# Both layer-norm applications moved from the vector engine to the scalar engine as a scale-and-bias activation, with the bias computed on GpSimd

A Trainium2 kernel in raw Bass, reviewed for correctness before it was run.

## The reference

~~~python
import numpy as np
import jax
import jax.numpy as jnp
def _softmax(x, axis=-1):
    return jax.nn.softmax(x, axis=axis)
def _gelu(x):
    return jax.nn.gelu(x, approximate=True)
def _silu(x):
    return jax.nn.silu(x)
def _sigmoid(x):
    return jax.nn.sigmoid(x)
def _layernorm(x, axis=-1, eps=1e-05):
    m = jnp.mean(x, axis=axis, keepdims=True)
    v = jnp.var(x, axis=axis, keepdims=True)
    return (x - m) / jnp.sqrt(v + eps)
def _scatter_add(tgt, idx, src, axis=0):
    return tgt.at[idx].add(src)
def _segment_sum(src, seg, n):
    return jax.ops.segment_sum(src, seg, n)
kernel_name = 'mk_xattn_ffn_d1_seqx_r8_46d9ff'
def setup_inputs(seed: int=0):
    np.random.seed(seed)
    _w = jnp.asarray
    def _rec_inputs():
        import jax
        import jax.numpy as jnp
        _rk = jax.random.key(seed)
        x = 2.818e-05 + 1 * jax.random.normal(jax.random.fold_in(_rk, 1), (64, 64, 128), jnp.float32)
        _lenS = 64 - jax.random.randint(jax.random.fold_in(_rk, 7), (64,), 0, max(1, 64 // 4) + 1, jnp.int32)
        _lenS2 = 64 - jax.random.randint(jax.random.fold_in(_rk, 8), (64,), 0, max(1, 64 // 4) + 1, jnp.int32)
        _ctx_2048P = jax.random.normal(jax.random.fold_in(_rk, 11), (64, 16, 256), jnp.float32)
        _ctx_2048c = jax.random.dirichlet(jax.random.fold_in(_rk, 511), 0.3 * jnp.ones((16,), jnp.float32), (64, 64))
        _ctx_2048t = jnp.einsum('bsk,bkd->bsd', _ctx_2048c, _ctx_2048P)
        _ctx_2048t = _ctx_2048t * jax.lax.rsqrt(jnp.mean(jnp.square(_ctx_2048t)) + 1e-12) * 0.953939
        ctx_2048 = -0.000125008 + 0.999885 * (_ctx_2048t + 0.3 * jax.random.normal(jax.random.fold_in(_rk, 611), (64, 64, 256), jnp.float32))
        _validS = jnp.arange(64)[None, :] < _lenS[:, None]
        _validS2 = jnp.arange(64)[None, :] < _lenS2[:, None]
        _causal = jnp.tril(jnp.ones((64, 64), dtype=bool))
        mask_BxS2_fk1 = jnp.where(jnp.broadcast_to(_validS2[:, :], (64, 64)), 1.0, 0.0).astype(jnp.float32)
        return (x, ctx_2048, mask_BxS2_fk1)
    x, ctx_2048, mask_BxS2_fk1 = _rec_inputs()
    def _L0_xattn_setup():
        import jax, jax.numpy as jnp
        import numpy as np
        B, S, T = (32, 64, 64)
        SRC_SIZE, TGT_SIZE, OUT_SIZE, NUM_HEAD = (256, 128, 128, 8)
        HEAD_DIM = OUT_SIZE // NUM_HEAD
        key = jax.random.key(seed)
        ks = jax.random.split(key, 12)
        src = jax.random.normal(ks[0], (B, S, SRC_SIZE), dtype=jnp.float32)
        tgt = jax.random.normal(ks[1], (B, T, TGT_SIZE), dtype=jnp.float32)
        src_mask = (jax.random.uniform(ks[2], (B, S)) > 0.3).astype(jnp.float32)
        src_mask = src_mask.at[:, 0].set(1.0)
        tgt_mask = (jax.random.uniform(ks[3], (B, T)) > 0.3).astype(jnp.float32)
        tgt_mask = tgt_mask.at[:, 0].set(1.0)
        def lin(k, out_f, in_f):
            return jax.random.normal(k, (out_f, in_f), dtype=jnp.float32) / np.sqrt(in_f)
        W_src = lin(ks[4], 2 * OUT_SIZE, SRC_SIZE)
        b_src = jnp.zeros((2 * OUT_SIZE,), jnp.float32)
        W_tgt = lin(ks[5], OUT_SIZE, TGT_SIZE)
        b_tgt = jnp.zeros((OUT_SIZE,), jnp.float32)
        W_out = lin(ks[6], OUT_SIZE, OUT_SIZE + TGT_SIZE)
        b_out = jnp.zeros((OUT_SIZE,), jnp.float32)
        return {'src': src, 'tgt': tgt, 'src_mask': src_mask, 'tgt_mask': tgt_mask, 'W_src': W_src, 'b_src': b_src, 'W_tgt': W_tgt, 'b_tgt': b_tgt, 'W_out': W_out, 'b_out': b_out}
    _L0_xattn_all = _L0_xattn_setup()
    _L0_xattn_in = {k: v for k, v in _L0_xattn_all.items() if k in ('W_src', 'b_src', 'W_tgt', 'b_tgt', 'W_out', 'b_out')}
    del _L0_xattn_all
    def _L0_ffn_setup():
        import jax, jax.numpy as jnp
        import numpy as np
        BLOCK = 16
        _GRID = jnp.array([0.0, 0.5, 1.0, 1.5, 2.0, 3.0, 4.0, 6.0], dtype=jnp.float32)
        _MID = jnp.array([0.25, 0.75, 1.25, 1.75, 2.5, 3.5, 5.0], dtype=jnp.float32)
        def fp4_quant_dequant(x):
            shape = x.shape
            xb = x.reshape(shape[:-1] + (shape[-1] // BLOCK, BLOCK))
            scale = jnp.max(jnp.abs(xb), axis=-1, keepdims=True) / 6.0
            scale = jnp.maximum(scale, jnp.float32(1e-12))
            xn = xb / scale
            idx = jnp.searchsorted(_MID, jnp.abs(xn))
            q = _GRID[idx] * jnp.sign(xn) * scale
            return q.reshape(shape)
        def fp4_linear(x, w):
            xq = fp4_quant_dequant(x)
            wq = fp4_quant_dequant(w)
            return jnp.einsum('bsk,nk->bsn', xq, wq)
        key = jax.random.key(seed)
        k1, k2, k3, k4 = jax.random.split(key, 4)
        H, I = (128, 352)
        x = jax.random.normal(k1, (4, 512, H), dtype=jnp.float32)
        w_gate = jax.random.normal(k2, (I, H), dtype=jnp.float32) * 0.02
        w_up = jax.random.normal(k3, (I, H), dtype=jnp.float32) * 0.02
        w_down = jax.random.normal(k4, (H, I), dtype=jnp.float32) * 0.02
        return {'x': x, 'w_gate': w_gate, 'w_up': w_up, 'w_down': w_down}
    _L0_ffn_all = _L0_ffn_setup()
    _L0_ffn_in = {k: v for k, v in _L0_ffn_all.items() if k in ('w_gate', 'w_up', 'w_down')}
    del _L0_ffn_all
    return {'x': x, 'ctx_2048': ctx_2048, 'mask_BxS2_fk1': mask_BxS2_fk1, 'L0_xattn_W_src': _L0_xattn_in['W_src'], 'L0_xattn_b_src': _L0_xattn_in['b_src'], 'L0_xattn_W_tgt': _L0_xattn_in['W_tgt'], 'L0_xattn_b_tgt': _L0_xattn_in['b_tgt'], 'L0_xattn_W_out': _L0_xattn_in['W_out'], 'L0_xattn_b_out': _L0_xattn_in['b_out'], 'L0_ffn_w_gate': _L0_ffn_in['w_gate'], 'L0_ffn_w_up': _L0_ffn_in['w_up'], 'L0_ffn_w_down': _L0_ffn_in['w_down']}
def reference(x, ctx_2048, mask_BxS2_fk1, L0_xattn_W_src, L0_xattn_b_src, L0_xattn_W_tgt, L0_xattn_b_tgt, L0_xattn_W_out, L0_xattn_b_out, L0_ffn_w_gate, L0_ffn_w_up, L0_ffn_w_down):
    import jax
    import jax.numpy as jnp
    def _L0_xattn_ref(src, tgt, src_mask, tgt_mask, W_src, b_src, W_tgt, b_tgt, W_out, b_out):
        import jax, jax.numpy as jnp
        import numpy as np
        B, S, T = (32, 64, 64)
        SRC_SIZE, TGT_SIZE, OUT_SIZE, NUM_HEAD = (256, 128, 128, 8)
        HEAD_DIM = OUT_SIZE // NUM_HEAD
        b, s, _ = src.shape
        t = tgt.shape[1]
        src_trans = jnp.einsum('bsf,of->bso', src, W_src) + b_src
        tgt_trans = jnp.einsum('btf,of->bto', tgt, W_tgt) + b_tgt
        src_trans = src_trans * src_mask[:, :, None]
        tgt_trans = tgt_trans * tgt_mask[:, :, None]
        src_key, src_val = jnp.split(src_trans, 2, axis=2)
        k = src_key.reshape(b, s, NUM_HEAD, HEAD_DIM)
        v = src_val.reshape(b, s, NUM_HEAD, HEAD_DIM)
        q = tgt_trans.reshape(b, t, NUM_HEAD, HEAD_DIM)
        scores = jnp.einsum('bthd,bshd->bhts', q, k) / np.sqrt(HEAD_DIM)
        scores = jnp.where(src_mask[:, None, None, :] == 0, -jnp.inf, scores)
        attn = jax.nn.softmax(scores, axis=-1)
        tgt_update = jnp.einsum('bhts,bshd->bthd', attn, v).reshape(b, t, OUT_SIZE)
        cat_tgt = jnp.concatenate([tgt, tgt_update], axis=2)
        return jnp.einsum('btf,of->bto', cat_tgt, W_out) + b_out
    def _L0_ffn_ref(x, w_gate, w_up, w_down):
        import jax, jax.numpy as jnp
        import numpy as np
        BLOCK = 16
        _GRID = jnp.array([0.0, 0.5, 1.0, 1.5, 2.0, 3.0, 4.0, 6.0], dtype=jnp.float32)
        _MID = jnp.array([0.25, 0.75, 1.25, 1.75, 2.5, 3.5, 5.0], dtype=jnp.float32)
        def fp4_quant_dequant(x):
            shape = x.shape
            xb = x.reshape(shape[:-1] + (shape[-1] // BLOCK, BLOCK))
            scale = jnp.max(jnp.abs(xb), axis=-1, keepdims=True) / 6.0
            scale = jnp.maximum(scale, jnp.float32(1e-12))
            xn = xb / scale
            idx = jnp.searchsorted(_MID, jnp.abs(xn))
            q = _GRID[idx] * jnp.sign(xn) * scale
            return q.reshape(shape)
        def fp4_linear(x, w):
            xq = fp4_quant_dequant(x)
            wq = fp4_quant_dequant(w)
            return jnp.einsum('bsk,nk->bsn', xq, wq)
        gate = fp4_linear(x, w_gate)
        y = fp4_linear(x, w_up)
        h = jax.nn.silu(gate) * y
        return fp4_linear(h, w_down)
    x = x + _L0_xattn_ref(ctx_2048, _layernorm(x, axis=-1), mask_BxS2_fk1, mask_BxS2_fk1, L0_xattn_W_src, L0_xattn_b_src, L0_xattn_W_tgt, L0_xattn_b_tgt, L0_xattn_W_out, L0_xattn_b_out)
    x = x + _L0_ffn_ref(_layernorm(x, axis=-1), L0_ffn_w_gate, L0_ffn_w_up, L0_ffn_w_down)
    return x
_drawn_inputs = setup_inputs
def setup_inputs(seed=0):
    import zlib
    import numpy as np
    out = dict(_drawn_inputs(seed))
    spreads = {'L0_xattn_b_src': (0.0, 0.1), 'L0_xattn_b_tgt': (0.0, 0.645), 'L0_xattn_b_out': (0.0, 0.1)}
    factors = {'L0_ffn_w_gate': 7.428, 'L0_ffn_w_up': 7.264, 'L0_ffn_w_down': 7.328}
    for name, (base, spread) in spreads.items():
        noise = np.random.default_rng([zlib.crc32(name.encode()), seed]).standard_normal(out[name].shape)
        drawn = base * np.exp(spread * noise) if base else spread * noise
        out[name] = jnp.asarray(drawn.astype(out[name].dtype))
    for name, factor in factors.items():
        out[name] = (out[name] * factor).astype(out[name].dtype)
    return out
~~~

## The kernel before

This version passed the check below.

Parts that the change does not touch are left out, as marked.

~~~python
from contextlib import ExitStack
import concourse.bass as bass
from concourse import mybir
F32 = mybir.dt.float32
BF16 = mybir.dt.bfloat16
ALU = mybir.AluOpType
ACT = mybir.ActivationFunctionType
AX = mybir.AxisListType
P = 128
B, S, D = 64, 64, 128
C = 256
I = 352
H, HD = 8, 16
BLK = 16
TILES = 4
GT = TILES * P
NG = B * S // GT
PAIRS = H // 2
IP = 384
NB_X, NB_H = D // BLK, I // BLK
WP = 88
WR = I // WP
WBLK = 2 * WR * NB_X
WALL = WBLK + IP // BLK
EPS = 1e-5
BIG = 1e30
FLOOR = 1.0 + 2.0 ** -20
MAGIC = 2.0 ** 22
SIXTH_UP = (1.0 + 2.0 ** -22) / 6.0
TINY, TINY_UP = 1e-12, 1e-12 * (1.0 + 2.0 ** -22)
def past(value):
    return not isinstance(value, int) or value > 0
def run_steps(eng, step, after=(None, None)):
    for k in range(2):
        step(k // 2, k % 2)
# ... lines 36 to 42 left out
def run_lagged(eng, step, after_first):
# ... lines 44 to 47 left out
    with eng.Fori(1, NG // 2 - 1) as h:
        step(h, 1)
        step(h + 1, 0)
    for k in range(NG - 1, NG + 2):
        step(k // 2, k % 2)
def on(g):
    return not isinstance(g, int) or 0 <= g < NG
def xattn_ffn(nc, x, ctxT, mask, mask_rows, WsT, bkvq, WtT, WoT, bo, wg, wu, wd, out):
    with ExitStack() as ctx:
        def sb(name, shape, dt=F32):
            return ctx.enter_context(nc.sbuf_tensor(name, shape, dt))
        def bank(name):
            return ctx.enter_context(nc.psum_tensor(name, [P, 512], F32))
        def sem(name):
            return ctx.enter_context(nc.semaphore(name))
        def sems(name, n=2):
            return [sem(f"{name}{i}") for i in range(n)]
        ident = sb("ident", [P, P])
        neg_ident = sb("neg_ident", [P, P], BF16)
        sel = sb("sel", [2, 2, S], BF16)
        minus_half = sb("minus_half", [P, TILES])
        wsT = sb("wsT", [P, 2, 2 * D])
        wtT = sb("wtT", [P, D])
# ... lines 71 to 75 left out
        guT = sb("guT", [P, 2, I])
        wdT = sb("wdT", [P, 3, D])
        x_all = sb("x_all", [P, NG * TILES, D])
        xq_all = sb("xq_all", [P, NG * TILES, D])
        cT = [sb(f"cT{s}", [P, 2, GT]) for s in range(2)]
        mask_bc = [sb(f"mask_bc{s}", [P, GT]) for s in range(2)]
        mask_b = [sb(f"mask_b{s}", [2, TILES, S]) for s in range(2)]
        neg_mask = [sb(f"neg_mask{s}", [2, TILES, S], BF16) for s in range(2)]
        st1, mv1 = sb("st1", [P, TILES, 6]), sb("mv1", [P, TILES, 2])
        ve1, rs1 = sb("ve1", [P, TILES]), sb("rs1", [P, TILES])
        xn = sb("xn", [P, TILES, D])
        xnT = [sb(f"xnT{s}", [P, GT]) for s in range(2)]
        q_m = [sb(f"q_m{s}", [P, GT]) for s in range(2)]
        kf = [sb(f"kf{s}", [P, GT]) for s in range(2)]
        k_bd = [sb(f"k_bd{s}", [P, H, GT]) for s in range(2)]
        val = [sb(f"val{s}", [P, TILES, 2, PAIRS, 2 * HD]) for s in range(2)]
        mx = [sb(f"mx{i}", [P, H], BF16) for i in range(2)]
        prob = [sb(f"prob{j}", [P, H * S]) for j in range(TILES)]
        den = [sb(f"den{i}", [P, H]) for i in range(2)]
        rden = [sb(f"rden{i}", [P, H]) for i in range(2)]
        probT = [sb(f"probT{i}", [P, PAIRS, P]) for i in range(2)]
        updT = sb("updT", [P, GT])
        st2, mv2 = sb("st2", [P, TILES, 6]), sb("mv2", [P, TILES, 2])
        ve2, rs2 = sb("ve2", [P, TILES]), sb("rs2", [P, TILES])
        xn2 = sb("xn2", [P, TILES * NB_X, BLK])
        am2, sc2, up2, iv2 = (sb(n, [P, TILES * NB_X]) for n in ("am2", "sc2", "up2", "iv2"))
        y2, a2, u2, r2 = (sb(n, [P, TILES * NB_X, BLK]) for n in ("y2", "a2", "u2", "r2"))
        xqs = [sb(f"xqs{s}", [P, TILES, D]) for s in range(2)]
        xqT = [sb(f"xqT{s}", [P, GT]) for s in range(2)]
        sg = [sb(f"sg{i}", [P, I]) for i in range(2)]
        hh = [sb(f"hh{i}", [P, I]) for i in range(2)]
        amh, uph = sb("amh", [P, NB_H]), sb("uph", [P, NB_H])
        sch = [sb(f"sch{j}", [P, NB_H]) for j in range(TILES)]
# ... lines 109 to 122 left out
        g_bank, u_bank, ht_bank, t_bank, d_bank = banks[0:2], banks[2:4], banks[4:6], banks[6], banks[7]
        held = {n: sem(f"held_{n}") for n in ("sp", "pool", "dve")}
        ld_w, ld_fw, ld_x, ld_c, ld_m = sem("ld_w"), sem("ld_fw"), sems("ld_x"), sems("ld_c"), sems("ld_m")
        mv_k, ld_q, out_d = sems("mv_k"), sems("ld_q"), sems("out_d")
        c_zero, c_id, k_zero, v_zero = (sem(n) for n in ("c_zero", "c_id", "k_zero", "v_zero"))
        fw_zero, w_zero, w_t, w_sb = (sem(n) for n in ("fw_zero", "w_zero", "w_t", "w_sb"))
        wam_ok, wup_ok, wiv_ok, wy_ok, wa_ok, wu_ok, wr_ok, wq_ok = (
            sem(n) for n in ("wam_ok", "wup_ok", "wiv_ok", "wy_ok", "wa_ok", "wu_ok", "wr_ok", "wq_ok"))
        pe_xnT, pe_k, pe_q, pe_v, pe_ox = (sem(n) for n in ("pe_xnT", "pe_k", "pe_q", "pe_v", "pe_ox"))
        pe_sb, pe_mx, pe_pt, pe_av, pe_ou = (sem(n) for n in ("pe_sb", "pe_mx", "pe_pt", "pe_av", "pe_ou"))
        stat1, aggr1, var1, rstd1, xn_ok, xb_ok, nm_ok = (
            sem(n) for n in ("stat1", "aggr1", "var1", "rstd1", "xn_ok", "xb_ok", "nm_ok"))
        xnT_sb, kf_ok, qm_ok, v_sb, x1_ok = (sem(n) for n in ("xnT_sb", "kf_ok", "qm_ok", "v_sb", "x1_ok"))
        mx_ok, den_ok, p_ok, rd_ok, pn_ok, pT_sb, updT_sb, x2_ok = (
            sem(n) for n in ("mx_ok", "den_ok", "p_ok", "rd_ok", "pn_ok", "pT_sb", "updT_sb", "x2_ok"))
        stat2, aggr2, var2, rstd2, xn2_ok, am2_ok, sc2_ok, up2_ok, iv2_ok, y2_ok, a2_ok, u2_ok, r2_ok, xq_ok = (
            sem(n) for n in ("stat2", "aggr2", "var2", "rstd2", "xn2_ok", "am2_ok", "sc2_ok", "up2_ok",
                             "iv2_ok", "y2_ok", "a2_ok", "u2_ok", "r2_ok", "xq_ok"))
        pe_T, pe_gu, pe_hT, pe_dn = (sem(n) for n in ("pe_T", "pe_gu", "pe_hT", "pe_dn"))
        xqT_sb, sg_ok, h_ok, amh_ok, sch_ok, uph_ok, ivh_ok, yh_ok = (
            sem(n) for n in ("xqT_sb", "sg_ok", "h_ok", "amh_ok", "sch_ok", "uph_ok", "ivh_ok", "yh_ok"))
        ah_ok, uh_ok, rh_ok, hq_ok, hT_sb, yo_ok = (
            sem(n) for n in ("ah_ok", "uh_ok", "rh_ok", "hq_ok", "hT_sb", "yo_ok"))
        x_tiles = x.rearrange("(n p) d -> p n d", p=P)
        out_tiles = out.rearrange("(n p) d -> p n d", p=P)
        cT_halves = ctxT.rearrange("(c p) t -> p c t", p=P)
        mask_tiles = mask.rearrange("(n b) s -> b n s", b=2)
        def tiles(g, n=TILES, j=0):
            return bass.ds(g * TILES + j, n)
        block = ctx.enter_context(nc.Block())
        @block.sync
        def _(sp):
            def load(h, par):
                g, s = h * 2 + par, par
                if past(g - 1):
                    sp.wait_ge(xn_ok, g - 1)
                    sp.sem_inc(held["sp"], 1)
                sp.dma_start(x_all[:, tiles(g), :], x_tiles[:, tiles(g), :]).then_inc(ld_x[s], 16)
                if past(g - 1):
                    sp.wait_ge(pe_v, g - 1)
                    sp.sem_inc(held["sp"], 1)
                if past(g - 1):
                    sp.wait_ge(pe_k, g - 1)
                    sp.sem_inc(held["sp"], 1)
                sp.dma_start(cT[s][:, :, :], cT_halves[:, :, bass.ds(g * GT, GT)]).then_inc(ld_c[s], 16)
                if past(g - 1):
# ... lines 169 to 173 left out
                sp.dma_start(mask_bc[s][:, :],
                             mask_rows[:, bass.ds(g * GT, GT)].to_broadcast([P, GT])).then_inc(ld_m[s], 16)
                sp.dma_start(mask_b[s][:, :, :], mask_tiles[:, tiles(g), :]).then_inc(ld_m[s], 16)
            def spread_k(h, par):
                g, s = h * 2 + par, par
# ... lines 179 to 185 left out
                for i in range(H):
                    sp.dma_start(k_bd[s][HD * i:HD * (i + 1), i, :], kf[s][HD * i:HD * (i + 1), :]).then_inc(mv_k[s], 16)
            def ld(dst, src, s):
                sp.dma_start(dst, src).then_inc(s, 16)
            for s in range(2):
                sp.sem_inc(out_d[s], 16)
# ... lines 192 to 209 left out
            def xq_load(h, par):
# ... lines 211 to 213 left out
                if past(g - 1):
                    sp.wait_ge(pe_T, g - 1)
                    sp.sem_inc(held["sp"], 1)
                sp.dma_start(xqs[s][:, :, :], xq_all[:, tiles(g), :]).then_inc(ld_q[s], 16)
            def store(h, par):
                g, s = h * 2 + par, par
                sp.wait_ge(yo_ok, g + 1)
                sp.sem_inc(held["sp"], 1)
                sp.dma_start(out_tiles[:, tiles(g), :], y_out[s][:, :, :]).then_inc(out_d[s], 16)
            for k in range(4):
                xq_load(k // 2, k % 2)
            with sp.Fori(2, NG // 2) as h:
                for par in range(2):
                    xq_load(h, par)
                    store(h - 2, par)
            for k in range(NG - 4, NG):
                store(k // 2, k % 2)
            for s in range(2):
                sp.wait_ge(out_d[s], 16 * (NG // 2) + 16)
        @block.gpsimd
        def _(pool):
            pool.sem_inc(y2_ok, 1)
            pool.sem_inc(xq_ok, 1)
            nc.gpsimd.memset(ident[:, :], 0.0).then_inc(c_zero, 1)
            nc.gpsimd.memset(neg_ident[:, :], 0.0).then_inc(c_zero, 1)
            nc.gpsimd.memset(sel[:, :, :], 0.0).then_inc(c_zero, 1)
            nc.gpsimd.memset(minus_half[:, :], -0.5).then_inc(c_zero, 1)
            pool.wait_ge(c_zero, 4)
            nc.gpsimd.affine_select(out=ident[:, :], in_=ident[:, :], compare_op=ALU.not_equal, fill=1.0,
                                    base=0, pattern=[[-1, P]], channel_multiplier=1).then_inc(c_id, 1)
            nc.gpsimd.affine_select(out=neg_ident[:, :], in_=neg_ident[:, :], compare_op=ALU.not_equal, fill=-1.0,
                                    base=0, pattern=[[-1, P]], channel_multiplier=1).then_inc(c_id, 1)
            nc.gpsimd.affine_select(out=sel[:, :, :], in_=sel[:, :, :], compare_op=ALU.not_equal, fill=1.0,
                                    base=0, pattern=[[-1, 2], [0, S]], channel_multiplier=1).then_inc(c_id, 1)
            def rstd(var_sem, var, ok, res, g):
                pool.wait_ge(var_sem, g + 1)
                nc.gpsimd.tensor_tensor(res[:, :], var[:, :], minus_half[:, :], ALU.pow).then_inc(ok, 1)
            def add_bias(g):
                pool.wait_ge(ld_w, 16 * 5)
                pool.wait_ge(xn_ok, g + 1)
                xs = x_all[:, tiles(g), :]
                nc.gpsimd.tensor_tensor(xs, xs, b_out[:, :, :].to_broadcast([P, TILES, D]), ALU.add).then_inc(xb_ok, 1)
            def mask_rows_of(h, par):
                g, s = h * 2 + par, par
                pool.wait_ge(ld_m[s], (h + 1) * 32)
                if past((g - 1) * TILES):
                    pool.wait_ge(pe_sb, (g - 1) * TILES)
                pool.sem_inc(held["pool"], 1)
                nc.gpsimd.tensor_scalar(neg_mask[s][:, :, :], mask_b[s][:, :, :], BIG, -BIG,
                                        ALU.mult, ALU.add).then_inc(nm_ok, 1)
            def y_of(g):
                pool.wait_ge(iv2_ok, g + 1)
                if past(g):
                    pool.wait_ge(r2_ok, g + 1)
                nc.gpsimd.tensor_tensor(y2[:, :, :], xn2[:, :, :],
                                        iv2[:, :].unsqueeze(2).to_broadcast([P, TILES * NB_X, BLK]),
                                        ALU.mult).then_inc(y2_ok, 1)
            def xq_of(g):
                pool.wait_ge(r2_ok, g + 2)
                nc.gpsimd.tensor_tensor(xq_all[:, tiles(g), :].rearrange("p t (n k) -> p (t n) k", k=BLK),
                                        r2[:, :, :],
                                        sc2[:, :].unsqueeze(2).to_broadcast([P, TILES * NB_X, BLK]),
                                        ALU.mult).then_inc(xq_ok, 1)
            def normalise_probs(n, j):
                pool.wait_ge(rd_ok, n + 1)
                p3 = prob[j][:, :].rearrange("p (h s) -> p h s", h=H)
                nc.gpsimd.tensor_tensor(p3, p3, rden[j % 2][:, :].unsqueeze(2).to_broadcast([P, H, S]),
                                        ALU.mult).then_inc(pn_ok, 1)
            def attn_step(h, par):
                g1 = h * 2 + par
                g2, g4 = g1 - 1, g1 - 3
                for j in range(TILES):
                    if lagged(g2, g2 * TILES + j - 1):
                        normalise_probs(g2 * TILES + j - 1, (j - 1) % TILES)
                    if j == 0 and on(g4):
                        rstd(var2, ve2, rstd2, rs2, g4)
                    if j == 1 and on(g1 + 1):
                        rstd(var1, ve1, rstd1, rs1, g1 + 1)
                    if j == 1 and on(g1):
                        mask_rows_of(h, par)
                    if j == 2 and on(g4):
                        y_of(g4)
                    if j == 3 and on(g1 + 1):
                        add_bias(g1 + 1)
                    if j == 3 and on(g4):
                        xq_of(g4)
            def weights_y():
                pool.wait_ge(wiv_ok, 1)
                nc.gpsimd.tensor_tensor(wq_y[:, :, :], w_all[:, :, :],
                                        wq_iv[:, :].unsqueeze(2).to_broadcast([P, WALL, BLK]), ALU.mult).then_inc(wy_ok, 1)
            def weights_scaled():
                pool.wait_ge(wr_ok, 1)
                nc.gpsimd.tensor_tensor(w_all[:, :, :], wq_r[:, :, :],
                                        wq_nsc[:, :].unsqueeze(2).to_broadcast([P, WALL, BLK]), ALU.mult).then_inc(wq_ok, 1)
            rstd(var1, ve1, rstd1, rs1, 0)
            nc.gpsimd.memset(k_bd[0][:, H // 2:H, :], 0.0).then_inc(k_zero, 1)
            for s in range(2):
                nc.gpsimd.memset(val[s][:, :, :, :, :], 0.0).then_inc(v_zero, 1)
            weights_y()
            add_bias(0)
            nc.gpsimd.memset(k_bd[1][:, :, :], 0.0).then_inc(k_zero, 1)
            for i in range(2):
                nc.gpsimd.memset(hq[i][:, I:IP], 0.0).then_inc(fw_zero, 1)
            run_lagged(pool, attn_step, weights_scaled)
            rstd(var2, ve2, rstd2, rs2, NG - 1)
            def y_tile(n, i):
                pool.wait_ge(ivh_ok, n + 1)
                if past(n - 1):
                    pool.wait_ge(rh_ok, n - 1)
                nc.gpsimd.tensor_tensor(yh[i][:, :].rearrange("p (n k) -> p n k", k=BLK),
                                        hh[i][:, :].rearrange("p (n k) -> p n k", k=BLK),
                                        ivh[i][:, :].unsqueeze(2).to_broadcast([P, NB_H, BLK]),
                                        ALU.mult).then_inc(yh_ok, 1)
            def hq_tile(n, j):
                i = j % 2
                pool.wait_ge(rh_ok, n + 1)
                if past(n - 1):
                    pool.wait_ge(pe_hT, n - 1)
                nc.gpsimd.tensor_tensor(hq[i][:, 0:I].rearrange("p (n k) -> p n k", k=BLK),
                                        rh[i][:, :].rearrange("p (n k) -> p n k", k=BLK),
                                        sch[j][:, :].unsqueeze(2).to_broadcast([P, NB_H, BLK]),
                                        ALU.mult).then_inc(hq_ok, 1)
            def ffn_step(h, par):
                g = h * 2 + par
                for j in range(TILES):
# ... lines 339 to 341 left out
                    if on(g):
                        y_tile(n, j % 2)
            run_steps(pool, ffn_step, (lambda: y_of(NG - 1), lambda: xq_of(NG - 1)))
        @block.scalar
        def _(act):
            def xnT_evac(g, s):
                act.wait_ge(pe_xnT, g + 1)
                if past(g - 1):
                    act.wait_ge(pe_ox, g - 1)
                nc.scalar.copy(xnT[s][:, :], w0[:, :]).then_inc(xnT_sb, 1)
            def k_evac(g, h, s):
                act.wait_ge(ld_w, 16 * 5)
                act.wait_ge(pe_k, g + 1)
                if past(h):
                    act.wait_ge(mv_k[s], 16 * H * h)
                nc.scalar.activation(kf[s][:, :], w1[:, :], ACT.Identity, bias=b_k).then_inc(kf_ok, 1)
            def v_evac(g, s):
                act.wait_ge(pe_v, g + 1)
# ... lines 360 to 368 left out
            def exp(n, j):
                act.wait_ge(pe_mx, n + 1)
                if past(n - 3):
                    act.wait_ge(pe_pt, n - 3)
                nc.scalar.activation(prob[j][:, :], sb_bank[j % 2][:, :], ACT.Exp, scale=float(HD) ** -0.5).then_inc(p_ok, 1)
            def updT_evac(g, s):
                act.wait_ge(pe_av, (g + 1) * TILES)
                if past(g):
                    act.wait_ge(pe_ou, g + 1)
                nc.scalar.activation(updT[:, :], av_bank[s][:, :], ACT.Identity, bias=b_v).then_inc(updT_sb, 1)
            def probT_evac(n, i):
                act.wait_ge(pe_pt, n + 1)
                if past(n - 1):
                    act.wait_ge(pe_av, n - 1)
                nc.scalar.copy(probT[i][:, :, :].rearrange("p a t -> p (a t)"), pt_bank[i][:, :]).then_inc(pT_sb, 1)
            def y2_abs(g):
                act.wait_ge(y2_ok, g + 2)
                if past(g):
                    act.wait_ge(r2_ok, g + 1)
                nc.scalar.activation(a2[:, :, :], y2[:, :, :], ACT.Abs, scale=MAGIC).then_inc(a2_ok, 1)
            def weights_abs():
                act.wait_ge(wy_ok, 1)
                nc.scalar.activation(wq_a[:, :, :], wq_y[:, :, :], ACT.Abs, scale=MAGIC).then_inc(wa_ok, 1)
            def weight_evac(c):
                act.wait_ge(w_t, c + 1)
# ... lines 394 to 396 left out
                    nc.scalar.copy(wdT[:, :, :].rearrange("p c n -> p (c n)"), w0[:, 0:IP]).then_inc(w_sb, 1)
            act.dma_start(wsT[:, :, :], WsT.rearrange("(c p) o -> p c o", p=P)).then_inc(ld_w, 16)
            act.dma_start(b_kvq[:, :], bkvq).then_inc(ld_w, 16)
            act.dma_start(wtT[:, :], WtT).then_inc(ld_w, 16)
            act.wait_ge(w_zero, 2)
            for r, w in ((0, wg), (1, wu)):
                act.dma_start(w_all[0:WP, r * WBLK // 2:(r + 1) * WBLK // 2, :].rearrange("p (r n) k -> p r (n k)", r=WR),
                              w.rearrange("(r p) k -> p r k", p=WP)).then_inc(ld_fw, 16)
            act.dma_start(w_all[:, WBLK:WBLK + NB_H, :].rearrange("p n k -> p (n k)"), wd).then_inc(ld_fw, 16)
            act.wait_ge(c_zero, 4)
            nc.scalar.activation(warm[:, :], minus_half[:, :], ACT.Exp)
            def attn_step(h, par):
                g1 = h * 2 + par
                g2, g3, g4 = g1 - 1, g1 - 2, g1 - 3
                for j in range(TILES):
                    if lagged(g2, g2 * TILES + j - 2):
                        probT_evac(g2 * TILES + j - 2, j % 2)
                    if on(g1) and j == 0:
                        xnT_evac(g1, par)
                    if on(g3) and j == 2:
                        updT_evac(g3, par)
                    if on(g2):
                        exp(g2 * TILES + j, j)
                    if on(g1) and j == 0:
                        k_evac(g1, h, par)
                    if on(g1) and j == 2:
                        v_evac(g1, par)
                    if on(g4) and j == 2:
                        y2_abs(g4)
                    if isinstance(g1, int) and g1 == NG and j < 3:
                        weight_evac(j)
            run_lagged(act, attn_step, weights_abs)
            nc.scalar.activation(warm[:, :], minus_half[:, :], ACT.Silu)
            def xqT_evac(g, s):
                act.wait_ge(pe_T, g + 1)
                if past((g - 1) * TILES):
                    act.wait_ge(pe_gu, (g - 1) * TILES)
                nc.scalar.copy(xqT[s][:, :], t_bank[:, :]).then_inc(xqT_sb, 1)
            def silu(n, i):
                act.wait_ge(pe_gu, n + 1)
                if past(n - 1):
                    act.wait_ge(h_ok, n - 1)
                nc.scalar.activation(sg[i][:, :], g_bank[i][:, 0:I], ACT.Silu).then_inc(sg_ok, 1)
            def h_abs(n, i):
                act.wait_ge(yh_ok, n + 1)
                if past(n - 1):
                    act.wait_ge(rh_ok, n - 1)
                nc.scalar.activation(ah[i][:, :], yh[i][:, :], ACT.Abs, scale=MAGIC).then_inc(ah_ok, 1)
            def hT_evac(n, i):
                act.wait_ge(pe_hT, n + 1)
# ... lines 447 to 450 left out
            def ffn_step(h, par):
                g = h * 2 + par
                for j in range(TILES):
# ... lines 454 to 458 left out
                    if lagged(g, n - 1):
                        h_abs(n - 1, (j - 1) % 2)
                    if j == 1 and on(g + 1):
                        xqT_evac(g + 1, 1 - par)
            for k in range(2):
                ffn_step(0, k)
            y2_abs(NG - 1)
            with act.Fori(1, NG // 2 - 1) as h:
                for par in range(2):
                    ffn_step(h, par)
            for k in range(NG - 2, NG + 1):
                ffn_step(k // 2, k % 2)
        @block.vector
        def _(dve):
            dve.sem_inc(x2_ok, 1)
            dve.sem_inc(r2_ok, 1)
            nc.vector.memset(w_all[64:P, 0:WBLK, :], 0.0).then_inc(w_zero, 1)
            nc.vector.memset(w_all[:, WBLK + NB_H:WALL, :], 0.0).then_inc(w_zero, 1)
            nc.vector.memset(k_bd[0][:, 0:H // 2, :], 0.0).then_inc(k_zero, 1)
            def stats(g, st, ok):
                dve.sem_inc(held["dve"], 1)
                for j in range(TILES):
                    last = nc.vector.bn_stats(st[:, j, :], x_all[:, tiles(g, 1, j), :].rearrange("p a d -> p (a d)"))
                last.then_inc(ok, 1)
            def aggregate(g, st, mv, ve, st_ok, ag_ok, ok):
                dve.wait_ge(st_ok, g + 1)
                dve.sem_inc(held["dve"], 1)
                for j in range(TILES):
                    last = nc.vector.bn_aggr(mv[:, j, :], st[:, j, :])
                last.then_inc(ag_ok, 1)
                dve.wait_ge(ag_ok, g + 1)
                nc.vector.tensor_scalar(ve[:, :], mv[:, :, 1], EPS, None, ALU.add).then_inc(ok, 1)
            def normalise(g, mv, rs, rs_ok, dst, ok):
                dve.wait_ge(rs_ok, g + 1)
                for j in range(TILES):
                    last = nc.vector.tensor_scalar(dst(j), x_all[:, tiles(g, 1, j), :].rearrange("p a d -> p (a d)"),
                                                   mv[:, j, 0:1], rs[:, j:j + 1], ALU.subtract, ALU.mult)
                last.then_inc(ok, 1)
            def s0_stats(h, par):
                g = h * 2 + par
                dve.wait_ge(ld_x[par], (h + 1) * 16)
                stats(g, st1, stat1)
                aggregate(g, st1, mv1, ve1, stat1, aggr1, var1)
            def s0_apply(g):
                if past(g):
                    dve.wait_ge(pe_xnT, g)
                normalise(g, mv1, rs1, rstd1, lambda j: xn[:, j, :], xn_ok)
            def q_masked(g, h, s):
                dve.wait_ge(pe_q, g + 1)
                dve.wait_ge(ld_m[s], (h + 1) * 32)
                if past((g - 1) * TILES):
                    dve.wait_ge(pe_sb, (g - 1) * TILES)
                nc.vector.scalar_tensor_tensor(out=q_m[s][:, :], in0=w0[:, :], scalar=b_q,
                                               in1=mask_bc[s][:, :], op0=ALU.add, op1=ALU.mult).then_inc(qm_ok, 1)
            def x1_add(g):
                dve.wait_ge(pe_ox, g + 1)
                dve.wait_ge(xb_ok, g + 1)
                xs = x_all[:, tiles(g), :]
                nc.vector.tensor_tensor(xs, w0[:, :].rearrange("p (t d) -> p t d", t=TILES), xs, ALU.add).then_inc(x1_ok, 1)
            def x2_add(g):
                dve.wait_ge(pe_ou, g + 2)
                dve.wait_ge(x1_ok, g + 1)
                xs = x_all[:, tiles(g), :]
                nc.vector.tensor_tensor(xs, w1[:, :].rearrange("p (t d) -> p t d", t=TILES), xs, ALU.add).then_inc(x2_ok, 1)
            def row_max(n, i):
# ... lines 524 to 529 left out
                i = j % 2
                dve.wait_ge(p_ok, n + 1)
                nc.vector.tensor_reduce(den[i][:, :], prob[j][:, :].rearrange("p (h s) -> p h s", h=H),
                                        AX.X, ALU.add).then_inc(den_ok, 1)
                dve.wait_ge(den_ok, n + 1)
                if past(n - 1):
                    dve.wait_ge(pn_ok, n - 1)
                nc.vector.reciprocal(rden[i][:, :], den[i][:, :]).then_inc(rd_ok, 1)
            def s3_scale(g):
                if past(g):
                    dve.wait_ge(y2_ok, g + 1)
                normalise(g, mv2, rs2, rstd2,
                          lambda j: xn2[:, j * NB_X:(j + 1) * NB_X, :].rearrange("p n k -> p (n k)"), xn2_ok)
                dve.wait_ge(xn2_ok, g + 1)
                nc.vector.tensor_reduce(am2[:, :], xn2[:, :, :], AX.X, ALU.max,
                                        apply_absolute_value=True).then_inc(am2_ok, 1)
                dve.wait_ge(am2_ok, g + 1)
                if past(g):
                    dve.wait_ge(xq_ok, g + 1)
                nc.vector.tensor_scalar(up2[:, :], am2[:, :], SIXTH_UP, TINY_UP, ALU.mult, ALU.max).then_inc(up2_ok, 1)
                nc.vector.tensor_scalar(sc2[:, :], am2[:, :], -1.0 / 6.0, -TINY, ALU.mult, ALU.min).then_inc(sc2_ok, 1)
                dve.wait_ge(up2_ok, g + 1)
                nc.vector.reciprocal(iv2[:, :], up2[:, :]).then_inc(iv2_ok, 1)
            def s3_round(g):
# ... lines 554 to 561 left out
                nc.vector.scalar_tensor_tensor(out=r2[:, :, :], in0=a2[:, :, :], scalar=FLOOR * MAGIC, in1=u2[:, :, :],
                                               op0=ALU.max, op1=ALU.subtract).then_inc(r2_ok, 1)
            def weights_scales():
                dve.wait_ge(ld_fw, 16 * 3)
# ... lines 566 to 568 left out
                dve.wait_ge(wam_ok, 1)
                nc.vector.tensor_scalar(wq_up[:, :], wq_am[:, :], SIXTH_UP, TINY_UP, ALU.mult, ALU.max).then_inc(wup_ok, 1)
                nc.vector.tensor_scalar(wq_nsc[:, :], wq_am[:, :], -1.0 / 6.0, -TINY, ALU.mult, ALU.min)
                dve.wait_ge(wup_ok, 1)
                nc.vector.reciprocal(wq_iv[:, :], wq_up[:, :]).then_inc(wiv_ok, 1)
            def weights_round():
                dve.wait_ge(wa_ok, 1)
                nc.vector.scalar_tensor_tensor(out=wq_u[:, :, :], in0=wq_a[:, :, :], scalar=FLOOR * MAGIC,
                                               in1=wq_y[:, :, :], op0=ALU.max, op1=ALU.add).then_inc(wu_ok, 1)
                dve.wait_ge(wu_ok, 1)
                nc.vector.scalar_tensor_tensor(out=wq_r[:, :, :], in0=wq_a[:, :, :], scalar=FLOOR * MAGIC,
                                               in1=wq_u[:, :, :], op0=ALU.max, op1=ALU.subtract).then_inc(wr_ok, 1)
            s0_stats(0, 0)
            s0_apply(0)
            weights_scales()
            def attn_step(h, par):
                g1 = h * 2 + par
                g2, g3, g4 = g1 - 1, g1 - 2, g1 - 3
                for j in range(TILES):
                    n = g2 * TILES + j
                    if lagged(g2, n - 1):
                        row_sum(n - 1, (j - 1) % TILES)
                    if on(g2):
                        row_max(n, j % 2)
                    if j == 0 and on(g1 + 1):
                        s0_stats(h + par, 1 - par)
                    if j == 1 and on(g1):
                        q_masked(g1, h, par)
                    if j == 1 and on(g4):
                        s3_scale(g4)
                    if j == 2 and on(g1 + 1):
                        s0_apply(g1 + 1)
                    if j == 3 and on(g4):
                        s3_round(g4)
                    if j == 3 and on(g1):
                        x1_add(g1)
                    if j == 3 and on(g3):
                        x2_add(g3)
                        s3_stats(g3)
            def s3_stats(g):
                dve.wait_ge(x2_ok, g + 2)
                stats(g, st2, stat2)
                aggregate(g, st2, mv2, ve2, stat2, aggr2, var2)
            run_lagged(dve, attn_step, weights_round)
            def h_product(n, i):
                dve.wait_ge(sg_ok, n + 1)
                if past(n - 1):
                    dve.wait_ge(yh_ok, n - 1)
                nc.vector.tensor_tensor(hh[i][:, :], u_bank[i][:, 0:I], sg[i][:, :], ALU.mult).then_inc(h_ok, 1)
            def h_max(n, i):
                dve.wait_ge(h_ok, n + 1)
                nc.vector.tensor_reduce(amh[:, :], hh[i][:, :].rearrange("p (n k) -> p n k", k=BLK), AX.X, ALU.max,
                                        apply_absolute_value=True).then_inc(amh_ok, 1)
            def h_scales(n, j):
                i = j % 2
                dve.wait_ge(amh_ok, n + 1)
                if past(n - 3):
                    dve.wait_ge(hq_ok, n - 3)
                nc.vector.tensor_scalar(uph[:, :], amh[:, :], SIXTH_UP, TINY_UP, ALU.mult, ALU.max).then_inc(uph_ok, 1)
                nc.vector.tensor_scalar(sch[j][:, :], amh[:, :], -1.0 / 6.0, -TINY,
                                        ALU.mult, ALU.min).then_inc(sch_ok, 1)
                dve.wait_ge(uph_ok, n + 1)
                nc.vector.reciprocal(ivh[i][:, :], uph[:, :]).then_inc(ivh_ok, 1)
# ... lines 632 to 637 left out
            def h_round_down(n, i):
# ... lines 639 to 641 left out
                nc.vector.scalar_tensor_tensor(out=rh[i][:, :], in0=ah[i][:, :], scalar=FLOOR * MAGIC, in1=uh[i][:, :],
                                               op0=ALU.max, op1=ALU.subtract).then_inc(rh_ok, 1)
            def residual(h, par):
                g, s = h * 2 + par, par
# ... lines 646 to 648 left out
                nc.vector.tensor_tensor(y_out[s][:, :, :], d_bank[:, :].rearrange("p (t d) -> p t d", t=TILES),
                                        x_all[:, tiles(g), :], ALU.add).then_inc(yo_ok, 1)
            def ffn_step(h, par):
                g = h * 2 + par
# ... lines 653 to 668 left out
        def _(pe):
            def xn_transpose(g):
                pe.wait_ge(xn_ok, g + 1)
                if past(g):
                    pe.wait_ge(x1_ok, g)
                for j in range(TILES):
                    last = nc.tensor.transpose(w0[:, j * P:(j + 1) * P], xn[:, j, :], ident[:, :])
                last.then_inc(pe_xnT, 1)
            def k_project(g, h, s):
                pe.wait_ge(ld_w, 16 * 5)
# ... lines 679 to 739 left out
            def weight_transpose(c):
                if c == 0:
                    pe.wait_ge(wq_ok, 1)
                    pe.wait_ge(x1_ok, NG)
                else:
                    pe.wait_ge(w_sb, c)
# ... lines 746 to 822 left out
            def down(n, g, j):
                if isinstance(n, int) and n == 0:
                    pe.wait_ge(x2_ok, NG + 1)
                pe.wait_ge(hT_sb, n + 1)
                if j == 0:
# ... lines 828 to 835 left out
            pe.wait_ge(fw_zero, 2)
            pe.wait_ge(p_ok, NG * TILES)
            pe.wait_ge(pT_sb, NG * TILES)
            pe.wait_ge(updT_sb, NG)
            def ffn_step(h, par):
                g = h * 2 + par
# ... lines 842 to 862 left out
def kernel(x, ctx_2048, mask_BxS2_fk1, L0_xattn_W_src, L0_xattn_b_src, L0_xattn_W_tgt, L0_xattn_b_tgt,
# ... lines 864 to 885 left out
    args = [nc.dram_tensor(f"in_{n}", a.shape, mybir.dt.from_np(a.dtype), kind="ExternalInput").ap()
            for n, a in arrays.items()]
    out = nc.dram_tensor("out_y", (B * S, D), F32, kind="ExternalOutput").ap()
# ... lines 889 to 892 left out
~~~

## The change

The change takes the eight normalise instructions per group off the vector engine, the busy one in the attention phase, and gives them to the scalar engine. The vector engine now also writes the negated mean. GpSimd forms rstd and then `nb = -mean * rstd`, and the scalar engine computes `x * rs + nb` with one `Identity` activation per tile. `xn_ok` and `xn2_ok` now come from the scalar engine, and new semaphores `nb1_ok` and `nb2_ok` guard the small statistic buffers.

~~~diff
--- before.py
+++ after.py
@@ -81,9 +81,9 @@
         mask_bc = [sb(f"mask_bc{s}", [P, GT]) for s in range(2)]
         mask_b = [sb(f"mask_b{s}", [2, TILES, S]) for s in range(2)]
         neg_mask = [sb(f"neg_mask{s}", [2, TILES, S], BF16) for s in range(2)]
         st1, mv1 = sb("st1", [P, TILES, 6]), sb("mv1", [P, TILES, 2])
-        ve1, rs1 = sb("ve1", [P, TILES]), sb("rs1", [P, TILES])
+        nm1, ve1, rs1, nb1 = (sb(n, [P, TILES]) for n in ("nm1", "ve1", "rs1", "nb1"))
         xn = sb("xn", [P, TILES, D])
         xnT = [sb(f"xnT{s}", [P, GT]) for s in range(2)]
         q_m = [sb(f"q_m{s}", [P, GT]) for s in range(2)]
         kf = [sb(f"kf{s}", [P, GT]) for s in range(2)]
@@ -95,9 +95,9 @@
         rden = [sb(f"rden{i}", [P, H]) for i in range(2)]
         probT = [sb(f"probT{i}", [P, PAIRS, P]) for i in range(2)]
         updT = sb("updT", [P, GT])
         st2, mv2 = sb("st2", [P, TILES, 6]), sb("mv2", [P, TILES, 2])
-        ve2, rs2 = sb("ve2", [P, TILES]), sb("rs2", [P, TILES])
+        nm2, ve2, rs2, nb2 = (sb(n, [P, TILES]) for n in ("nm2", "ve2", "rs2", "nb2"))
         xn2 = sb("xn2", [P, TILES * NB_X, BLK])
         am2, sc2, up2, iv2 = (sb(n, [P, TILES * NB_X]) for n in ("am2", "sc2", "up2", "iv2"))
         y2, a2, u2, r2 = (sb(n, [P, TILES * NB_X, BLK]) for n in ("y2", "a2", "u2", "r2"))
         xqs = [sb(f"xqs{s}", [P, TILES, D]) for s in range(2)]
@@ -128,8 +128,9 @@
         fw_zero, w_zero, w_t, w_sb = (sem(n) for n in ("fw_zero", "w_zero", "w_t", "w_sb"))
         wam_ok, wup_ok, wiv_ok, wy_ok, wa_ok, wu_ok, wr_ok, wq_ok = (
             sem(n) for n in ("wam_ok", "wup_ok", "wiv_ok", "wy_ok", "wa_ok", "wu_ok", "wr_ok", "wq_ok"))
         pe_xnT, pe_k, pe_q, pe_v, pe_ox = (sem(n) for n in ("pe_xnT", "pe_k", "pe_q", "pe_v", "pe_ox"))
+        nb1_ok, nb2_ok = sem("nb1_ok"), sem("nb2_ok")
         pe_sb, pe_mx, pe_pt, pe_av, pe_ou = (sem(n) for n in ("pe_sb", "pe_mx", "pe_pt", "pe_av", "pe_ou"))
         stat1, aggr1, var1, rstd1, xn_ok, xb_ok, nm_ok = (
             sem(n) for n in ("stat1", "aggr1", "var1", "rstd1", "xn_ok", "xb_ok", "nm_ok"))
         xnT_sb, kf_ok, qm_ok, v_sb, x1_ok = (sem(n) for n in ("xnT_sb", "kf_ok", "qm_ok", "v_sb", "x1_ok"))
@@ -244,11 +245,22 @@
             nc.gpsimd.affine_select(out=neg_ident[:, :], in_=neg_ident[:, :], compare_op=ALU.not_equal, fill=-1.0,
                                     base=0, pattern=[[-1, P]], channel_multiplier=1).then_inc(c_id, 1)
             nc.gpsimd.affine_select(out=sel[:, :, :], in_=sel[:, :, :], compare_op=ALU.not_equal, fill=1.0,
                                     base=0, pattern=[[-1, 2], [0, S]], channel_multiplier=1).then_inc(c_id, 1)
-            def rstd(var_sem, var, ok, res, g):
-                pool.wait_ge(var_sem, g + 1)
-                nc.gpsimd.tensor_tensor(res[:, :], var[:, :], minus_half[:, :], ALU.pow).then_inc(ok, 1)
+            def rstd1_of(g):
+                pool.wait_ge(var1, g + 1)
+                if past(g):
+                    pool.wait_ge(xn_ok, g)
+                nc.gpsimd.tensor_tensor(rs1[:, :], ve1[:, :], minus_half[:, :], ALU.pow).then_inc(rstd1, 1)
+                pool.wait_ge(rstd1, g + 1)
+                nc.gpsimd.tensor_tensor(nb1[:, :], nm1[:, :], rs1[:, :], ALU.mult).then_inc(nb1_ok, 1)
+            def rstd2_of(g):
+                pool.wait_ge(var2, g + 1)
+                if past(g):
+                    pool.wait_ge(xn2_ok, g + 1)
+                nc.gpsimd.tensor_tensor(rs2[:, :], ve2[:, :], minus_half[:, :], ALU.pow).then_inc(rstd2, 1)
+                pool.wait_ge(rstd2, g + 1)
+                nc.gpsimd.tensor_tensor(nb2[:, :], nm2[:, :], rs2[:, :], ALU.mult).then_inc(nb2_ok, 1)
             def add_bias(g):
                 pool.wait_ge(ld_w, 16 * 5)
                 pool.wait_ge(xn_ok, g + 1)
                 xs = x_all[:, tiles(g), :]
@@ -285,11 +297,11 @@
                 for j in range(TILES):
                     if lagged(g2, g2 * TILES + j - 1):
                         normalise_probs(g2 * TILES + j - 1, (j - 1) % TILES)
                     if j == 0 and on(g4):
-                        rstd(var2, ve2, rstd2, rs2, g4)
+                        rstd2_of(g4)
                     if j == 1 and on(g1 + 1):
-                        rstd(var1, ve1, rstd1, rs1, g1 + 1)
+                        rstd1_of(g1 + 1)
                     if j == 1 and on(g1):
                         mask_rows_of(h, par)
                     if j == 2 and on(g4):
                         y_of(g4)
@@ -304,9 +316,9 @@
             def weights_scaled():
                 pool.wait_ge(wr_ok, 1)
                 nc.gpsimd.tensor_tensor(w_all[:, :, :], wq_r[:, :, :],
                                         wq_nsc[:, :].unsqueeze(2).to_broadcast([P, WALL, BLK]), ALU.mult).then_inc(wq_ok, 1)
-            rstd(var1, ve1, rstd1, rs1, 0)
+            rstd1_of(0)
             nc.gpsimd.memset(k_bd[0][:, H // 2:H, :], 0.0).then_inc(k_zero, 1)
             for s in range(2):
                 nc.gpsimd.memset(val[s][:, :, :, :, :], 0.0).then_inc(v_zero, 1)
             weights_y()
@@ -314,9 +326,9 @@
             nc.gpsimd.memset(k_bd[1][:, :, :], 0.0).then_inc(k_zero, 1)
             for i in range(2):
                 nc.gpsimd.memset(hq[i][:, I:IP], 0.0).then_inc(fw_zero, 1)
             run_lagged(pool, attn_step, weights_scaled)
-            rstd(var2, ve2, rstd2, rs2, NG - 1)
+            rstd2_of(NG - 1)
             def y_tile(n, i):
                 pool.wait_ge(ivh_ok, n + 1)
                 if past(n - 1):
                     pool.wait_ge(rh_ok, n - 1)
@@ -375,8 +387,25 @@
                 act.wait_ge(pe_av, (g + 1) * TILES)
                 if past(g):
                     act.wait_ge(pe_ou, g + 1)
                 nc.scalar.activation(updT[:, :], av_bank[s][:, :], ACT.Identity, bias=b_v).then_inc(updT_sb, 1)
+            def normalise1(g):
+                act.wait_ge(nb1_ok, g + 1)
+                if past(g):
+                    act.wait_ge(pe_xnT, g)
+                for j in range(TILES):
+                    last = nc.scalar.activation(xn[:, j, :], x_all[:, tiles(g, 1, j), :].rearrange("p a d -> p (a d)"),
+                                                ACT.Identity, bias=nb1[:, j:j + 1], scale=rs1[:, j:j + 1])
+                last.then_inc(xn_ok, 1)
+            def normalise2(g):
+                act.wait_ge(nb2_ok, g + 1)
+                if past(g):
+                    act.wait_ge(y2_ok, g + 1)
+                for j in range(TILES):
+                    last = nc.scalar.activation(xn2[:, j * NB_X:(j + 1) * NB_X, :].rearrange("p n k -> p (n k)"),
+                                                x_all[:, tiles(g, 1, j), :].rearrange("p a d -> p (a d)"),
+                                                ACT.Identity, bias=nb2[:, j:j + 1], scale=rs2[:, j:j + 1])
+                last.then_inc(xn2_ok, 1)
             def probT_evac(n, i):
                 act.wait_ge(pe_pt, n + 1)
                 if past(n - 1):
                     act.wait_ge(pe_av, n - 1)
@@ -402,10 +431,12 @@
             for r, w in ((0, wg), (1, wu)):
                 act.dma_start(w_all[0:WP, r * WBLK // 2:(r + 1) * WBLK // 2, :].rearrange("p (r n) k -> p r (n k)", r=WR),
                               w.rearrange("(r p) k -> p r k", p=WP)).then_inc(ld_fw, 16)
             act.dma_start(w_all[:, WBLK:WBLK + NB_H, :].rearrange("p n k -> p (n k)"), wd).then_inc(ld_fw, 16)
+            act.sem_inc(xn2_ok, 1)
             act.wait_ge(c_zero, 4)
             nc.scalar.activation(warm[:, :], minus_half[:, :], ACT.Exp)
+            normalise1(0)
             def attn_step(h, par):
                 g1 = h * 2 + par
                 g2, g3, g4 = g1 - 1, g1 - 2, g1 - 3
                 for j in range(TILES):
@@ -418,15 +449,20 @@
                     if on(g2):
                         exp(g2 * TILES + j, j)
                     if on(g1) and j == 0:
                         k_evac(g1, h, par)
+                    if on(g4) and j == 0:
+                        normalise2(g4)
+                    if on(g1 + 1) and j == 1:
+                        normalise1(g1 + 1)
                     if on(g1) and j == 2:
                         v_evac(g1, par)
                     if on(g4) and j == 2:
                         y2_abs(g4)
                     if isinstance(g1, int) and g1 == NG and j < 3:
                         weight_evac(j)
             run_lagged(act, attn_step, weights_abs)
+            normalise2(NG - 1)
             nc.scalar.activation(warm[:, :], minus_half[:, :], ACT.Silu)
             def xqT_evac(g, s):
                 act.wait_ge(pe_T, g + 1)
                 if past((g - 1) * TILES):
@@ -479,31 +515,24 @@
                 dve.sem_inc(held["dve"], 1)
                 for j in range(TILES):
                     last = nc.vector.bn_stats(st[:, j, :], x_all[:, tiles(g, 1, j), :].rearrange("p a d -> p (a d)"))
                 last.then_inc(ok, 1)
-            def aggregate(g, st, mv, ve, st_ok, ag_ok, ok):
+            def aggregate(g, st, mv, nm, ve, st_ok, ag_ok, nb_ok, ok):
                 dve.wait_ge(st_ok, g + 1)
                 dve.sem_inc(held["dve"], 1)
                 for j in range(TILES):
                     last = nc.vector.bn_aggr(mv[:, j, :], st[:, j, :])
                 last.then_inc(ag_ok, 1)
                 dve.wait_ge(ag_ok, g + 1)
+                if past(g):
+                    dve.wait_ge(nb_ok, g)
+                nc.vector.tensor_scalar(nm[:, :], mv[:, :, 0], -1.0, None, ALU.mult)
                 nc.vector.tensor_scalar(ve[:, :], mv[:, :, 1], EPS, None, ALU.add).then_inc(ok, 1)
-            def normalise(g, mv, rs, rs_ok, dst, ok):
-                dve.wait_ge(rs_ok, g + 1)
-                for j in range(TILES):
-                    last = nc.vector.tensor_scalar(dst(j), x_all[:, tiles(g, 1, j), :].rearrange("p a d -> p (a d)"),
-                                                   mv[:, j, 0:1], rs[:, j:j + 1], ALU.subtract, ALU.mult)
-                last.then_inc(ok, 1)
             def s0_stats(h, par):
                 g = h * 2 + par
                 dve.wait_ge(ld_x[par], (h + 1) * 16)
                 stats(g, st1, stat1)
-                aggregate(g, st1, mv1, ve1, stat1, aggr1, var1)
-            def s0_apply(g):
-                if past(g):
-                    dve.wait_ge(pe_xnT, g)
-                normalise(g, mv1, rs1, rstd1, lambda j: xn[:, j, :], xn_ok)
+                aggregate(g, st1, mv1, nm1, ve1, stat1, aggr1, nb1_ok, var1)
             def q_masked(g, h, s):
                 dve.wait_ge(pe_q, g + 1)
                 dve.wait_ge(ld_m[s], (h + 1) * 32)
                 if past((g - 1) * TILES):
@@ -535,13 +564,9 @@
                 if past(n - 1):
                     dve.wait_ge(pn_ok, n - 1)
                 nc.vector.reciprocal(rden[i][:, :], den[i][:, :]).then_inc(rd_ok, 1)
             def s3_scale(g):
-                if past(g):
-                    dve.wait_ge(y2_ok, g + 1)
-                normalise(g, mv2, rs2, rstd2,
-                          lambda j: xn2[:, j * NB_X:(j + 1) * NB_X, :].rearrange("p n k -> p (n k)"), xn2_ok)
-                dve.wait_ge(xn2_ok, g + 1)
+                dve.wait_ge(xn2_ok, g + 2)
                 nc.vector.tensor_reduce(am2[:, :], xn2[:, :, :], AX.X, ALU.max,
                                         apply_absolute_value=True).then_inc(am2_ok, 1)
                 dve.wait_ge(am2_ok, g + 1)
                 if past(g):
@@ -578,9 +603,8 @@
                 dve.wait_ge(wu_ok, 1)
                 nc.vector.scalar_tensor_tensor(out=wq_r[:, :, :], in0=wq_a[:, :, :], scalar=FLOOR * MAGIC,
                                                in1=wq_u[:, :, :], op0=ALU.max, op1=ALU.subtract).then_inc(wr_ok, 1)
             s0_stats(0, 0)
-            s0_apply(0)
             weights_scales()
             def attn_step(h, par):
                 g1 = h * 2 + par
                 g2, g3, g4 = g1 - 1, g1 - 2, g1 - 3
@@ -595,10 +619,8 @@
                     if j == 1 and on(g1):
                         q_masked(g1, h, par)
                     if j == 1 and on(g4):
                         s3_scale(g4)
-                    if j == 2 and on(g1 + 1):
-                        s0_apply(g1 + 1)
                     if j == 3 and on(g4):
                         s3_round(g4)
                     if j == 3 and on(g1):
                         x1_add(g1)
@@ -607,9 +629,9 @@
                         s3_stats(g3)
             def s3_stats(g):
                 dve.wait_ge(x2_ok, g + 2)
                 stats(g, st2, stat2)
-                aggregate(g, st2, mv2, ve2, stat2, aggr2, var2)
+                aggregate(g, st2, mv2, nm2, ve2, stat2, aggr2, nb2_ok, var2)
             run_lagged(dve, attn_step, weights_round)
             def h_product(n, i):
                 dve.wait_ge(sg_ok, n + 1)
                 if past(n - 1):
~~~

## The check

The check is the build for the chip, then a run in the instruction-level simulator with its race detector on. The run must end, and the outputs must be finite and agree with the reference within bounds. The ways it can end:

A. it passes
B. a data race: two accesses to the same memory (SBUF, PSUM or DRAM) that nothing orders, a PSUM bank conflict among them
C. a semaphore race: a wait that different increments can meet, or an increment or clear that is not ordered with a wait and can change what the wait sees
D. deadlock or hang: instructions wait on each other for ever, whether the build finds the cycle, the simulator stops, or the run times out
E. NaN or inf turns up in an output or on the way
F. wrong values: finite, but they differ from the reference by more than the check allows
G. a read of memory that was never written or still holds another tile's data, or an access out of bounds
H. the build refuses the kernel: no space, an operand or instruction that the hardware rules do not allow, or a check of the builder such as low-precision accumulation
I. the chip stops the program with an error

## The review, before the run

With `NG = 8`, the attention steps visible in `run_lagged` are g1 = 3..6 symbolic in the `Fori` and 7, 8, 9 unrolled. The first three must be unrolled before the loop.

**Semaphore counts.**
- `xn_ok` rises once in `normalise1(0)` and once per step for groups 1..7, so 8 in all. The waits of `xn_transpose`, `add_bias` and `load` keep their old meaning.
- `xn2_ok` now starts at 1 through `act.sem_inc(xn2_ok, 1)`, and `s3_scale` was moved to `g + 2` to match. Group 0 of the second norm is first met inside the `Fori`, where `past(g)` is true. `rstd2_of` then waits for `xn2_ok >= 1`, which the initial increment meets.
- For group 7, `rstd2_of` needs `xn2_ok >= 8`, which is 1 plus groups 0..6. `s3_scale(7)` needs 9, supplied by the trailing `normalise2(NG - 1)`.
- `nb1_ok` and `nb2_ok` have one producer each and reach 8. `aggregate` waits for `g`, which means the previous group's bias is done.

**Buffers.**
- `nm`, `ve`: written on DVE, read on GpSimd after `var1` or `var2`. The `nm` write carries no increment, but the following `ve` instruction does. The kernel already relies on this in-order completion in the four `bn_stats` under one `last.then_inc`. Reuse is held by `dve.wait_ge(nb_ok, g)`.
- `rs1`, `nb1`: read by `normalise1`. GpSimd overwrites them only after `pool.wait_ge(xn_ok, g)`. The same-engine read of `rs1` waits on `rstd1`.
- `rs2`, `nb2`: the same, with `xn2_ok >= g + 1` under the offset.
- `xn`: overwritten after `pe_xnT >= g`, read after `xn_ok`.
- `xn2`: overwritten after `y2_ok >= g + 1`. With that semaphore's initial 1, this means `y_of(g-1)` is done. That in turn followed `iv2_ok`, hence the `am2` reduction.
- `x_all`: the scalar engine never waits on `ld_x`, but DVE does before `var1`, and `var1` leads to `nb1_ok`. `add_bias` overwrites only after `xn_ok`. `normalise2` follows `x2_ok` through the second statistics.
- `mv`: its readers are now only DVE, and `st_ok` of the next group comes after them in order.

**Deadlock.** This is where most doubt lay, because the scalar queue is in order and now blocks on GpSimd.
- `normalise2(g4)` at j = 0 needs GpSimd's j = 0 work. That work needs `row_sum(4*g2 - 1)` and the previous step's `s3_stats`. Both precede `row_max(4*g2)` on DVE, and `exp(4*g2)`, already passed on ACT, needed that `row_max`.
- `normalise1(g1+1)` at j = 1 needs `normalise_probs(4*g2)`. That depends on `exp(4*g2)` from ACT's j = 0, which is earlier. It also needs `s0_stats(g1+1)` at DVE's j = 0, whose x load waits only for `xn_ok >= g1`.
- `s3_scale(g4)` at DVE j = 1 needs ACT's j = 0. `y2_abs(g4)` at ACT j = 2 then closes the chain forwards.
- At start, `add_bias(0)` waits for `normalise1(0)`, which needs `rstd1_of(0)`, earlier in the same GpSimd stream.
- At the end, `normalise2(7)` precedes all FFN work on ACT and needs only attention-phase work.

**Build rules.** `Identity` takes `[P, 1]` scale and bias operands, which the Trainium skill's page "ScalarE: Activation LUTs" allows. The register-held `x_all` slice is the same expression the vector engine used. It is new on ACT, where earlier visible activations had static addresses. Four 16-byte-per-partition buffers and two semaphores are small additions. No PSUM access changes.

**Numerics.** `x * rs - mean * rs` equals the old `(x - mean) * rs` up to fp32 rounding. A rare FP4 threshold flip is possible, but reordered fp32 sums already caused such differences in the version that passed. `nm` and `nb` are fully written before any read.

Least trust: the scalar stream in `attn_step`, where the cross-engine waits of `normalise2` and `normalise1` now sit ahead of `v_evac` and the later `exp` calls, with part of the PE and SP order not shown.

A 0.86, B 0.04, C 0.02, D 0.03, E 0.005, F 0.02, G 0.005, H 0.02, I 0.00.

Forecast: A

## The result

The version passed the check.

## Why

Moving the two normalises to the scalar engine took away orderings that DVE's own program order used to give. It holds because each lost ordering was replaced by a wait.

**`rs1` and `rs2`.** Before, the reader `normalise` ran on DVE ahead of the next group's statistics, so the next `rstd` could not start early. Now the reader is ACT. `pool.wait_ge(xn_ok, g)` and `pool.wait_ge(xn2_ok, g + 1)` keep GpSimd from overwriting scales still in use. They are not the only cover: `add_bias(g-1)`, earlier on GpSimd, already waits for `xn_ok >= g`, and `y_of(g-1)`, also earlier there, waits for the `iv2_ok` that `s3_scale(g-1)` gives after its own wait for `xn2_ok >= g + 1`.

**`nm` and `ve`.** DVE used to wait on `rstd1` or `rstd2` inside `normalise`. That wait is gone, and `dve.wait_ge(nb_ok, g)` replaces it: the count `g` is reached when GpSimd has formed the bias of group g-1, by which its reads of both buffers are done. The `nm` write has no increment of its own and is published by the later `ve` instruction. `wq_nsc`, in the version that passed, is published in the same way.

**The offset of `xn2_ok`.** Group 0 of the second norm falls in the `Fori`, at g1 = 3, where `past(g)` is always true. `rstd2_of` therefore waits for 1, which `act.sem_inc(xn2_ok, 1)` supplies. Without that increment `rstd2_of(0)`, earlier in the chain, would wait for `normalise2(0)`, which waits for `nb2_ok` from `rstd2_of(0)`: a deadlock (not run). With the increment but `s3_scale` left at `g + 1`, group 0's wait would be met before `xn2` was written (not run). `dve.wait_ge(xn2_ok, g + 2)` makes the two agree: the last group needs 9, which is 1 plus eight normalises.

**`xn2` and `iv2`.** `s3_scale` lost its own wait on `y2_ok`. `normalise2` took it over, and `xn2_ok >= g + 2` carries it to DVE. So `y_of(g-1)` has read `iv2` before it is rewritten. DVE's `xq_ok` wait covers the same point, since `xq_of(g-1)` follows `y_of(g-1)` on GpSimd.

**`x_all`.** Neither `normalise1` nor `normalise2` waits on `ld_x` or `x2_ok`. Both reach it through DVE's statistics, `var1` or `var2`, and then `nb1_ok` or `nb2_ok`. `add_bias` still waits on `xn_ok` before changing the data.

**Progress.** ACT's j = 0 waits for GpSimd's j = 0, which needs DVE work placed earlier in the step or in the step before. ACT's j = 1 waits for GpSimd's j = 1, which needs `exp` from ACT's j = 0. The chain runs forwards, and the run ended.

**Numbers.** `x * rs - mean * rs` differs from `(x - mean) * rs` only by rounding. For the first norm, `x` is drawn with mean near 0 and unit spread, so the bias is small and little is lost to cancellation; the second norm's input is `x` plus the attention output, whose row means are not shown.

The evidence does not settle how many FP4 roundings flipped or how near the bound the result is. It does not show whether the change is faster. No run with any one wait removed is shown.

## On a chip

By the Trainium skill's page "VectorE: DVE Perf Modes", a same-engine read with no semaphore can see stale data on silicon; no such read was added, but publishing `nm` through the later `ve` increment assumes that DVE writes land in order, which rests on the code's own precedent. The gain in time is also open: the page "ScalarE: Activation LUTs" gives about 93 ns for each `[128,1]` pointer operand, and each new activation has two.

## The review in hindsight

The forecast was right. The step that decided it was counting `xn2_ok` with its initial 1 against both the `g + 1` and the `g + 2` waits, together with the reuse of `rs` and `nm` buffers.

Three gaps remain. The review did not ask what else the removed DVE wait on `y2_ok` had guarded: `iv2` is rewritten in `s3_scale` and read by `y_of`. That is safe through `normalise2` and through `xq_ok`, but it was not closed in writing.

The deadlock argument leans on "`exp(4*g2)`, already passed on ACT, needed that `row_max`". At g1 = 9, g2 is 8 and `on(g2)` is false, so no `exp` runs there while `normalise2(6)` does. That step is still safe: DVE's `s3_stats(6)` comes in step 8, `row_sum(31)` at the start of step 9 needs `exp(31)` from ACT's step 8, and neither needs anything from ACT's step 9.

"whose x load waits only for `xn_ok >= g1`" names that load's own wait, but the SP queue is in order, so the other waits queued before it count too. Part of that code is left out above.

## What to carry to other kernels

When work moves from one engine to another, list every ordering the old engine's program order and its deleted waits gave, for all buffers and not only the moved operands, and find the wait that now replaces each. When a semaphore gets an initial increment so that a loop's first symbolic trip can pass, shift every consumer's count and check the first and last trip with numbers. Trace the unrolled tail steps separately, since the instructions a progress argument rests on may be absent there.
